# A change to a kernel

A Trainium2 kernel in raw Bass. Each change is traced through the code before it is run; then its result is given, and at the end why.

## The kernel

This version passes the check below.

~~~python
from contextlib import ExitStack
import concourse.bass as bass
from concourse import mybir
F32 = mybir.dt.float32
F16 = mybir.dt.float16
BF16 = mybir.dt.bfloat16
I32 = mybir.dt.int32
ALU = mybir.AluOpType
ACT = mybir.ActivationFunctionType
P = 128
QUAD = 32
PER_GRAM = P // QUAD
N_ONE_HOT = 6
TABLE_K = 8
ONE_HOT_ROWS = 2048
def plan_tables(vocab):
    least = min(vocab)
    small = [f for f in range(len(vocab)) if vocab[f] == least and least % TABLE_K == 0 and least < ONE_HOT_ROWS]
    skip = (len(small) - N_ONE_HOT) // 2
    one_hot = small[skip:skip + N_ONE_HOT]
    runs = []
    for f in range(len(vocab)):
        if f in one_hot:
            continue
        if runs and runs[-1][-1] == f - 1 and len(runs[-1]) < 4:
            runs[-1].append(f)
        else:
            runs.append([f])
    return one_hot, runs
def dlrm_tower_kernel(nc, bottom, ids, tables, w1, b1, w2, b2, w3, out):
    B, FEAT = ids.shape
    D = bottom.shape[1]
    N1, N2 = w1.shape[1], w2.shape[1]
    CHUNKS = B // P
    COLS = FEAT - 1
    TILES = -(-COLS // PER_GRAM)
    PACKED = 2
    HALF = QUAD // 2
    WHOLE_TILES = range(2 * PACKED, TILES)
    SHARED_TILES = range(PACKED, 2 * PACKED)
    assert 2 * PACKED * PER_GRAM <= HALF < FEAT
    GROUPS = P // PER_GRAM
    GSTEP = 128
    PER_UNIT = 8
    UNITS = GROUPS // PER_UNIT
    K1 = N1 // P
    PAIR_ROWS = FEAT * (FEAT - 1) // 2
    BANK = 512
    one_hot, runs = plan_tables([t.shape[0] for t in tables])
    RUNS = len(runs)
    EARLY_RUNS = min(N_ONE_HOT - 1, RUNS)
    slot = {f: i for i, f in enumerate(f for run in runs for f in run)}
    TBL_ROWS = tables[one_hot[0]].shape[0]
    TP = TBL_ROWS // TABLE_K
    TP16 = TP // 16 * 16
    def tile_rows(t):
        return min(PER_GRAM, COLS - PER_GRAM * t) * QUAD
    pt_order = [("ids", 0), ("ids", 1)]
    for n in range(N_ONE_HOT):
        pt_order += [("ids", n + 2)] * (n + 2 < N_ONE_HOT) + [(0, n - 1)] * (0 < n <= EARLY_RUNS)
    pt_order += [(c, i) for c in range(CHUNKS) for i in range(RUNS) if (c, i) >= (0, EARLY_RUNS)]
    with ExitStack() as ctx:
        def sb(name, shape, dt=F32):
            return ctx.enter_context(nc.sbuf_tensor(name, shape, dt))
        def ps(name, shape):
            return ctx.enter_context(nc.psum_tensor(name, shape, F32))
        def sem(name):
            return ctx.enter_context(nc.semaphore(name))
        ids_sb = sb("ids_sb", [P, CHUNKS * FEAT], I32)
        ids_h = sb("ids_h", [P, N_ONE_HOT, CHUNKS], F16)
        ids_b = sb("ids_b", [P, 2, B], F16)
        row_i = sb("row_i", [P, TABLE_K], I32)
        row_f = sb("row_f", [P, TABLE_K])
        tbl = sb("tbl", [P, N_ONE_HOT, TABLE_K, D])
        part1 = sb("part1", [P, 2, TABLE_K, D], BF16)
        part2 = sb("part2", [P, 2, TABLE_K, D], BF16)
        part3 = sb("part3", [P, 2, TABLE_K, D], BF16)
        rest = sb("rest", [P, 2, TABLE_K, D])
        hot = sb("hot", [P, 2, TABLE_K, B], BF16)
        rows = sb("rows", [P, 2, len(slot), D])
        ET = sb("ET", [P, CHUNKS, P, QUAD])
        Z = sb("Z", [P, 2, TILES, P])
        W1Z = sb("W1Z", [P, TILES, N1])
        W1A = sb("W1A", [P, N1])
        W1B = sb("W1B", [P, N1])
        W1AB = sb("W1AB", [P, N1])
        W2S = sb("W2S", [P, K1, N2])
        W3S = sb("W3S", [P, N2])
        b1_sb = sb("b1_sb", [P, N1])
        b2_sb = sb("b2_sb", [P, N2])
        ident = sb("ident", [P, P])
        ident_h = sb("ident_h", [P, P], F16)
        bot = sb("bot", [P, CHUNKS, D])
        botT = sb("botT", [P, CHUNKS, P])
        H1 = sb("H1", [P, N1])
        H1T = sb("H1T", [P, K1, P])
        H2 = sb("H2", [P, N2])
        prod = sb("prod", [P, N2])
        y = sb("y", [P, CHUNKS])
        pT = [ps(f"pT{i}", [P, BANK]) for i in range(2)]
        pG = [ps(f"pG{i}", [P, PER_UNIT * GSTEP]) for i in range(2)]
        pH = ps("pH", [P, N1])
        pF = ps("pF", [P, N2])
        ids_in = sem("ids_in")
        tbl_in = [sem(f"tbl_in_{n}") for n in range(N_ONE_HOT)]
        bot_in = sem("bot_in")
        w1ab_in = sem("w1ab_in")
        weights_in = sem("weights_in")
        w1z_in = sem("w1z_in")
        rows_in = [[sem(f"rows_in_{c}_{i}") for i in range(RUNS)] for c in range(CHUNKS)]
        ident_zero = sem("ident_zero")
        ident_done = sem("ident_done")
        ident_h_done = sem("ident_h_done")
        row_i_done = sem("row_i_done")
        row_f_done = sem("row_f_done")
        ids_h_done = sem("ids_h_done")
        ids_spread = sem("ids_spread")
        ids_b_done = sem("ids_b_done")
        part1_done = sem("part1_done")
        part2_done = sem("part2_done")
        part3_done = sem("part3_done")
        rest_done = sem("rest_done")
        hot_done = sem("hot_done")
        looked_up = sem("looked_up")
        lookup_moved = sem("lookup_moved")
        pads_done = sem("pads_done")
        w1z_zeroed = sem("w1z_zeroed")
        w1ab_done = sem("w1ab_done")
        bot_transposed = sem("bot_transposed")
        bot_moved = sem("bot_moved")
        transposed = sem("transposed")
        et_act = sem("et_act")
        et_dve = sem("et_dve")
        grams = sem("grams")
        z_act = sem("z_act")
        z_dve = sem("z_dve")
        packed = sem("packed")
        dense1 = sem("dense1")
        h1_done = sem("h1_done")
        h1_transposed = sem("h1_transposed")
        h1t_done = sem("h1t_done")
        dense2 = sem("dense2")
        h2_done = sem("h2_done")
        y_done = sem("y_done")
        out_done = sem("out_done")
        block = ctx.enter_context(nc.Block())
        def mover(i):
            return (et_dve, et_act)[i % 2]
        def moved_until(c, i):
            return c * len(range(i % 2, RUNS, 2)) + i // 2 + 1
        @block.sync
        def _(sp):
            sp.dma_start(ids_sb[:, :], ids.rearrange("(p c) f -> p (c f)", c=CHUNKS)).then_inc(ids_in, 16)
            for n, f in enumerate(one_hot):
                t = tables[f].rearrange("(p k) d -> p k d", k=TABLE_K)
                sp.dma_start(tbl[0:TP16, n, :, :], t[0:TP16, :, :]).then_inc(tbl_in[n], 16)
                sp.dma_start(tbl[TP16:TP, n, :, :], t[TP16:TP, :, :]).then_inc(tbl_in[n], 16)
                if n == 1:
                    sp.dma_start(bot[:, :, :], bottom.rearrange("(p c) d -> p c d", c=CHUNKS)).then_inc(bot_in, 16)
            sp.dma_start(W1A[:, :], w1[0:D, :]).then_inc(w1ab_in, 16)
            sp.dma_start(W1B[:, :], w1[D + PAIR_ROWS:D + PAIR_ROWS + D, :]).then_inc(w1ab_in, 16)
            sp.wait_ge(w1z_zeroed, 1)
            for f in range(1, FEAT):
                t, r = divmod(f - 1, PER_GRAM)
                to, row = (t + PACKED, QUAD * r + HALF) if t < PACKED else (t, QUAD * r)
                at = D + f * (f - 1) // 2
                sp.dma_start(W1Z[row:row + f, to, :], w1[at:at + f, :]).then_inc(w1z_in, 16)
            sp.dma_start(b1_sb[:, :], b1.rearrange("(a n) -> a n", a=1).to_broadcast([P, N1])).then_inc(weights_in, 16)
            sp.dma_start(b2_sb[:, :], b2.rearrange("(a n) -> a n", a=1).to_broadcast([P, N2])).then_inc(weights_in, 16)
            sp.dma_start(W2S[:, :, :], w2.rearrange("(k p) n -> p k n", p=P)).then_inc(weights_in, 16)
            sp.dma_start(W3S[:, :], w3.rearrange("n a -> a n").to_broadcast([P, N2])).then_inc(weights_in, 16)
            for c in range(CHUNKS):
                sp.wait_ge(z_dve, (c + 1) * UNITS)
                sp.wait_ge(z_act, (c + 1) * UNITS)
                for r in range(PER_GRAM):
                    sp.dma_start(Z[QUAD * r + HALF:QUAD * (r + 1), c % 2, PACKED:2 * PACKED, :],
                                 Z[QUAD * r:QUAD * r + HALF, c % 2, 0:PACKED, :]).then_inc(packed, 16)
            sp.wait_ge(y_done, CHUNKS)
            sp.dma_start(out.rearrange("(p c) a -> p (c a)", c=CHUNKS), y[:, :]).then_inc(out_done, 16)
            sp.wait_ge(out_done, 16)
        @block.gpsimd
        def _(pool):
            pool.wait_ge(ident_zero, 1)
            pool.affine_select(out=ident[:, :], in_=ident[:, :], compare_op=ALU.not_equal, fill=1.0,
                               base=0, pattern=[[-1, P]], channel_multiplier=1).then_inc(ident_done, 1)
            pool.iota(row_i[:, :], pattern=[[1, TABLE_K]], base=0, channel_multiplier=TABLE_K).then_inc(row_i_done, 1)
            pool.wait_ge(ids_in, 16)
            for c in range(CHUNKS):
                for i, run in enumerate(runs):
                    if c >= 2:
                        pool.wait_ge(transposed, (c - 2) * RUNS + i + 1)
                    for f in run:
                        pool.indirect_dma_start(
                            out=rows[:, c % 2, slot[f], :], out_offset=None, in_=tables[f][:, :],
                            in_offset=bass.IndirectOffsetOnAxis(ap=ids_sb[:, c * FEAT + f:c * FEAT + f + 1], axis=0),
                        ).then_inc(rows_in[c][i], 16)
        def move_run(engine_copy, eng, c, i):
            eng.wait_ge(transposed, c * RUNS + i + 1)
            f0, n = runs[i][0], len(runs[i])
            engine_copy(ET[:, c, :, f0:f0 + n].rearrange("d p f -> d f p"),
                        pT[pt_order.index((c, i)) % 2][:, 0:n * P].rearrange("d (f p) -> d f p", p=P)
                        ).then_inc(mover(i), 1)
        def move_gram(engine_copy, eng, c, u, half, moved):
            eng.wait_ge(grams, c * UNITS + u + 1)
            if c >= 2 and u == 0:
                eng.wait_ge(dense1, c - 1)
            src = pG[(c * UNITS + u) % 2][:, :].rearrange("m (j n) -> m j n", n=GSTEP)
            at = u * PER_UNIT * PER_GRAM
            for s in (2 * half, 2 * half + 1):
                for r in range(PER_GRAM):
                    n = len(range(r, COLS, PER_GRAM))
                    last = engine_copy(
                        Z[QUAD * r:QUAD * r + QUAD, c % 2, 0:n, at + s:at + PER_UNIT * PER_GRAM:PER_GRAM],
                        src[QUAD * s:QUAD * s + QUAD, :, COLS * s + r:COLS * s + COLS:PER_GRAM].rearrange("m j t -> m t j"))
            last.then_inc(moved, 1)
        @block.scalar
        def _(act):
            def ids_and_part1(n):
                act.wait_ge(ids_spread, n + 1)
                if n >= 2:
                    act.wait_ge(hot_done, n - 1)
                nc.scalar.copy(ids_b[:, n % 2, :], pT[pt_order.index(("ids", n)) % 2][:, :]).then_inc(ids_b_done, 1)
                act.wait_ge(tbl_in[n], 32)
                if n >= 2:
                    act.wait_ge(looked_up, n - 1)
                nc.scalar.copy(part1[0:TP, n % 2, :, :], tbl[0:TP, n, :, :]).then_inc(part1_done, 1)
            def move_lookup(n):
                act.wait_ge(looked_up, n + 1)
                nc.scalar.copy(ET[:, :, :, one_hot[n]].rearrange("d c p -> d (c p)"),
                               pG[n % 2][:, 0:B]).then_inc(lookup_moved, 1)
            ids_and_part1(0)
            for n in range(N_ONE_HOT):
                act.wait_ge(rest_done, n + 1)
                nc.scalar.copy(part2[0:TP, n % 2, :, :], rest[0:TP, n % 2, :, :]).then_inc(part2_done, 1)
                if n + 1 < N_ONE_HOT:
                    ids_and_part1(n + 1)
                if n:
                    move_lookup(n - 1)
                if n >= 2 and (n - 2) % 2 == 1 and n - 2 < EARLY_RUNS:
                    move_run(nc.scalar.copy, act, 0, n - 2)
                if n == 0:
                    nc.scalar.memzero(W1Z[:, PACKED:TILES, :]).then_inc(w1z_zeroed, 1)
                if n == 1:
                    nc.scalar.memzero(ET[:, :, :, FEAT:QUAD]).then_inc(pads_done, 1)
            move_lookup(N_ONE_HOT - 1)
            def relu_h1t(c):
                act.wait_ge(h1_transposed, c + 1)
                nc.scalar.activation(H1T[:, :, :].rearrange("n k p -> n (k p)"), pH[:, :], ACT.Relu).then_inc(h1t_done, 1)
            def runs_of(c, first):
                for i in range(first, RUNS):
                    if i % 2 == 1:
                        move_run(nc.scalar.copy, act, c, i)
            runs_of(0, max(N_ONE_HOT - 2, 0))
            for c in range(CHUNKS):
                for u in range(UNITS):
                    move_gram(nc.scalar.copy, act, c, u, 1, z_act)
                if c + 1 < CHUNKS:
                    runs_of(c + 1, 0)
                relu_h1t(c)
        @block.vector
        def _(dve):
            nc.vector.memset(ident[:, :], 0.0).then_inc(ident_zero, 1)
            dve.wait_ge(row_i_done, 1)
            nc.vector.tensor_copy(row_f[:, :], row_i[:, :]).then_inc(row_f_done, 1)
            dve.wait_ge(ident_done, 1)
            nc.vector.tensor_copy(ident_h[:, :], ident[:, :]).then_inc(ident_h_done, 1)
            dve.wait_ge(ids_in, 16)
            ids_cf = ids_sb[:, :].rearrange("p (c f) -> p c f", f=FEAT)
            for n, f in enumerate(one_hot):
                nc.vector.tensor_copy(ids_h[:, n, :], ids_cf[:, :, f]).then_inc(ids_h_done, 1)
            dve.wait_ge(row_f_done, 1)
            for n in range(N_ONE_HOT):
                dve.wait_ge(ids_b_done, n + 1)
                if n >= 2:
                    dve.wait_ge(looked_up, n - 1)
                for k in range(TABLE_K):
                    last = nc.vector.tensor_scalar(hot[0:TP, n % 2, k, :], ids_b[0:TP, n % 2, :], row_f[0:TP, k:k + 1],
                                                   None, ALU.is_equal)
                last.then_inc(hot_done, 1)
                dve.wait_ge(part1_done, n + 1)
                if n >= 2:
                    dve.wait_ge(part2_done, n - 1)
                nc.vector.tensor_tensor(rest[0:TP, n % 2, :, :], tbl[0:TP, n, :, :], part1[0:TP, n % 2, :, :],
                                        ALU.subtract).then_inc(rest_done, 1)
                if n == 3:
                    dve.wait_ge(w1ab_in, 32)
                    nc.vector.tensor_tensor(W1AB[:, :], W1A[:, :], W1B[:, :], ALU.add).then_inc(w1ab_done, 1)
                if n == 2:
                    dve.wait_ge(bot_transposed, 1)
                    nc.vector.tensor_copy(botT[:, :, :].rearrange("d c p -> d (c p)"), pH[:, :]).then_inc(bot_moved, 1)
                dve.wait_ge(part2_done, n + 1)
                dve.wait_ge(rest_done, n + 1)
                nc.vector.tensor_tensor(part3[0:TP, n % 2, :, :], rest[0:TP, n % 2, :, :], part2[0:TP, n % 2, :, :],
                                        ALU.subtract).then_inc(part3_done, 1)
                if n >= 2 and (n - 2) % 2 == 0 and n - 2 < EARLY_RUNS:
                    move_run(nc.vector.tensor_copy, dve, 0, n - 2)
            def bias_h1(c):
                dve.wait_ge(dense1, c + 1)
                if c == 0:
                    dve.wait_ge(weights_in, 4 * 16)
                if c:
                    dve.wait_ge(h1_transposed, c)
                nc.vector.tensor_tensor(H1[:, :], pH[:, :], b1_sb[:, :], ALU.add).then_inc(h1_done, 1)
            def dense3(c):
                dve.wait_ge(dense2, c + 1)
                nc.vector.tensor_tensor(H2[:, :], pF[:, :], b2_sb[:, :], ALU.add).then_inc(h2_done, 1)
                dve.wait_ge(h2_done, c + 1)
                nc.vector.scalar_tensor_tensor(out=prod[:, :], in0=H2[:, :], scalar=0.0, in1=W3S[:, :],
                                               op0=ALU.max, op1=ALU.mult, accum_out=y[:, c:c + 1]).then_inc(y_done, 1)
            def runs_of(c, first):
                for i in range(first, RUNS):
                    if i % 2 == 0:
                        move_run(nc.vector.tensor_copy, dve, c, i)
            runs_of(0, max(N_ONE_HOT - 2, 0))
            for c in range(CHUNKS):
                for u in range(UNITS):
                    move_gram(nc.vector.tensor_copy, dve, c, u, 0, z_dve)
                if c:
                    dense3(c - 1)
                if c + 1 < CHUNKS:
                    runs_of(c + 1, 0)
                bias_h1(c)
            dense3(CHUNKS - 1)
        @block.tensor
        def _(pe):
            def free_pt(use):
                k = pt_order.index(use)
                if k >= 2:
                    before = pt_order[k - 2]
                    if before[0] == "ids":
                        pe.wait_ge(ids_b_done, before[1] + 1)
                    else:
                        pe.wait_ge(mover(before[1]), moved_until(*before))
                return pT[k % 2]
            def spread_ids(n):
                pe.wait_ge(ids_h_done, n + 1)
                bank = free_pt(("ids", n))
                for c in range(CHUNKS):
                    last = nc.tensor.matmul(bank[:, c * P:(c + 1) * P], ids_h[:, n, c:c + 1].to_broadcast([P, P]),
                                            ident_h[:, :], start=True, stop=True)
                last.then_inc(ids_spread, 1)
            def transpose_run(c, i):
                pe.wait_ge(rows_in[c][i], 16 * len(runs[i]))
                bank = free_pt((c, i))
                for x, f in enumerate(runs[i]):
                    last = nc.tensor.transpose(bank[:, x * P:(x + 1) * P], rows[:, c % 2, slot[f], :], ident[:, :])
                last.then_inc(transposed, 1)
            def transpose_h1(c):
                pe.wait_ge(h1_done, c + 1)
                for k in range(K1):
                    last = nc.tensor.transpose(pH[:, k * P:(k + 1) * P], H1[:, k * P:(k + 1) * P], ident[:, :])
                last.then_inc(h1_transposed, 1)
            def dense_layer2(c):
                pe.wait_ge(h1t_done, c + 1)
                if c:
                    pe.wait_ge(h2_done, c)
                for k in range(K1):
                    last = nc.tensor.matmul(pF[:, :], H1T[:, k, :], W2S[:, k, :], start=k == 0, stop=k == K1 - 1)
                last.then_inc(dense2, 1)
            pe.wait_ge(ident_h_done, 1)
            spread_ids(0)
            spread_ids(1)
            for n in range(N_ONE_HOT):
                if n == 1:
                    pe.wait_ge(bot_in, 16)
                    for c in range(CHUNKS):
                        last = nc.tensor.transpose(pH[:, c * P:(c + 1) * P], bot[:, c, :], ident[:, :])
                    last.then_inc(bot_transposed, 1)
                if n >= 2:
                    pe.wait_ge(lookup_moved, n - 1)
                pe.wait_ge(hot_done, n + 1)
                for x, (part, done) in enumerate(((part1, part1_done), (part2, part2_done), (part3, part3_done))):
                    pe.wait_ge(done, n + 1)
                    for k in range(TABLE_K):
                        last = nc.tensor.matmul(pG[n % 2][:, 0:B], part[0:TP, n % 2, k, :], hot[0:TP, n % 2, k, :],
                                                start=x == 0 and k == 0, stop=x == 2 and k == TABLE_K - 1)
                last.then_inc(looked_up, 1)
                if n + 2 < N_ONE_HOT:
                    spread_ids(n + 2)
                if 0 < n <= EARLY_RUNS:
                    transpose_run(0, n - 1)
            for i in range(EARLY_RUNS, RUNS):
                transpose_run(0, i)
            pe.wait_ge(lookup_moved, N_ONE_HOT)
            pe.wait_ge(pads_done, 1)
            for c in range(CHUNKS):
                for i in range(max(RUNS - 2, 0), RUNS):
                    pe.wait_ge(mover(i), moved_until(c, i))
                for u in range(UNITS):
                    k = c * UNITS + u
                    if k >= 2:
                        pe.wait_ge(z_dve, k - 1)
                        pe.wait_ge(z_act, k - 1)
                    for j in range(PER_UNIT):
                        s0 = PER_GRAM * (u * PER_UNIT + j)
                        last = nc.tensor.matmul(pG[k % 2][:, j * GSTEP:j * GSTEP + PER_GRAM * COLS],
                                                ET[:, c, s0:s0 + PER_GRAM, :],
                                                ET[:, c, s0:s0 + PER_GRAM, 1:FEAT], start=True, stop=True)
                    last.then_inc(grams, 1)
                if c == 0:
                    pe.wait_ge(bot_moved, 1)
                    pe.wait_ge(w1ab_done, 1)
                    pe.wait_ge(w1z_in, 16 * COLS)
                    pe.wait_ge(weights_in, 4 * 16)
                else:
                    dense_layer2(c - 1)
                nc.tensor.matmul(pH[:, :], botT[:, c, :], W1AB[:, :], start=True, stop=False)
                pe.wait_ge(z_dve, (c + 1) * UNITS)
                pe.wait_ge(z_act, (c + 1) * UNITS)
                tiles = [*WHOLE_TILES, *SHARED_TILES]
                for x, t in enumerate(tiles):
                    if t == SHARED_TILES[0]:
                        pe.wait_ge(packed, 16 * PER_GRAM * (c + 1))
                    k = tile_rows(t)
                    last = nc.tensor.matmul(pH[:, :], Z[0:k, c % 2, t, :], W1Z[0:k, t, :], start=False,
                                            stop=t == tiles[-1])
                    if c + 1 < CHUNKS and t != tiles[-1]:
                        transpose_run(c + 1, x)
                last.then_inc(dense1, 1)
                if c + 1 < CHUNKS:
                    for i in range(len(tiles) - 1, RUNS):
                        transpose_run(c + 1, i)
                transpose_h1(c)
            dense_layer2(CHUNKS - 1)
def kernel(**inputs):
    import numpy as np
    import concourse.bacc as bacc
    from concourse.bass_utils import run_bass_kernel_spmd
    n_tables = sum(name.startswith("tbl_") for name in inputs)
    names = ["r_bottom_mlp_out", "ids"] + [f"tbl_{i}" for i in range(n_tables)] + ["W_top1", "b_top1", "W_top2", "b_top2", "W_top3"]
    nc = bacc.Bacc("TRN2", target_bir_lowering=False, num_devices=1)
    arrays, aps = {}, {}
    for name in names:
        a = np.ascontiguousarray(inputs[name])
        arrays[f"in_{name}"] = a
        aps[name] = nc.dram_tensor(f"in_{name}", a.shape, mybir.dt.from_np(a.dtype), kind="ExternalInput").ap()
    out = nc.dram_tensor("out_y", (inputs["ids"].shape[0], 1), F32, kind="ExternalOutput").ap()
    dlrm_tower_kernel(nc, aps["r_bottom_mlp_out"], aps["ids"], [aps[f"tbl_{i}"] for i in range(n_tables)],
                      aps["W_top1"], aps["b_top1"], aps["W_top2"], aps["b_top2"], aps["W_top3"], out)
    r = run_bass_kernel_spmd(nc, [arrays], core_ids=[0])
    return r.results[0]["out_y"]
~~~

## The check

Each version is built for the chip and then run in the instruction-level simulator with its race detector on. The run must end, and the outputs must be finite and agree with the reference within bounds. A version can fail by a data race, a semaphore race, a deadlock, NaN or inf, wrong values, a read of memory that it has not written, or a refusal by the build. The simulator fills memory that was never written with NaN and refuses most reads of bytes that still belong to an earlier tile. The race detector takes semaphore waits and drains, with what follows from them, as order. Queue order serves between TensorE's matmuls and transposes, except in the row-tile case below; on another engine it does not order a compute instruction's write after an earlier compute instruction's read, whatever the distance. It also counts as data races, when nothing orders them, two engines on one PSUM bank and 32-partition quadrant, reads included; two matmuls from different row tiles of one tiling mode into one bank and quadrant; and two Pool instructions in which different Q7 cores both read or both write the same 16 partitions, the cores being counted from each operand's start partition. A wait on an engine's compute instruction covers its earlier compute instructions. Most reads of SBUF or PSUM bytes last written under another tensor's name are refused, padding included.

## Change 1, to the kernel above

~~~diff
--- before.py
+++ after.py
@@ -1,4 +1,5 @@
 from contextlib import ExitStack
+from itertools import combinations
 import concourse.bass as bass
 from concourse import mybir
 F32 = mybir.dt.float32
@@ -10,23 +11,24 @@
 P = 128
 QUAD = 32
 PER_GRAM = P // QUAD
-N_ONE_HOT = 6
+N_ONE_HOT = 5
 TABLE_K = 8
 ONE_HOT_ROWS = 2048
 def plan_tables(vocab):
     least = min(vocab)
     small = [f for f in range(len(vocab)) if vocab[f] == least and least % TABLE_K == 0 and least < ONE_HOT_ROWS]
-    skip = (len(small) - N_ONE_HOT) // 2
-    one_hot = small[skip:skip + N_ONE_HOT]
-    runs = []
-    for f in range(len(vocab)):
-        if f in one_hot:
-            continue
-        if runs and runs[-1][-1] == f - 1 and len(runs[-1]) < 4:
-            runs[-1].append(f)
-        else:
-            runs.append([f])
-    return one_hot, runs
+    def runs_without(one_hot):
+        runs = []
+        for f in range(len(vocab)):
+            if f in one_hot:
+                continue
+            if runs and runs[-1][-1] == f - 1 and len(runs[-1]) < 4:
+                runs[-1].append(f)
+            else:
+                runs.append([f])
+        return runs
+    one_hot = min(combinations(small, N_ONE_HOT), key=lambda fs: len(runs_without(fs)))
+    return one_hot, runs_without(one_hot)
 def dlrm_tower_kernel(nc, bottom, ids, tables, w1, b1, w2, b2, w3, out):
     B, FEAT = ids.shape
     D = bottom.shape[1]
@@ -53,8 +55,10 @@
     TBL_ROWS = tables[one_hot[0]].shape[0]
     TP = TBL_ROWS // TABLE_K
     TP16 = TP // 16 * 16
+    BIAS_ROW = (COLS - PER_GRAM * (TILES - 1)) * QUAD
+    assert 0 < BIAS_ROW < P
     def tile_rows(t):
-        return min(PER_GRAM, COLS - PER_GRAM * t) * QUAD
+        return P if t < TILES - 1 else BIAS_ROW + 1
     pt_order = [("ids", 0), ("ids", 1)]
     for n in range(N_ONE_HOT):
         pt_order += [("ids", n + 2)] * (n + 2 < N_ONE_HOT) + [(0, n - 1)] * (0 < n <= EARLY_RUNS)
@@ -86,20 +90,18 @@
         W1AB = sb("W1AB", [P, N1])
         W2S = sb("W2S", [P, K1, N2])
         W3S = sb("W3S", [P, N2])
-        b1_sb = sb("b1_sb", [P, N1])
         b2_sb = sb("b2_sb", [P, N2])
         ident = sb("ident", [P, P])
         ident_h = sb("ident_h", [P, P], F16)
         bot = sb("bot", [P, CHUNKS, D])
         botT = sb("botT", [P, CHUNKS, P])
-        H1 = sb("H1", [P, N1])
         H1T = sb("H1T", [P, K1, P])
         H2 = sb("H2", [P, N2])
         prod = sb("prod", [P, N2])
         y = sb("y", [P, CHUNKS])
         pT = [ps(f"pT{i}", [P, BANK]) for i in range(2)]
         pG = [ps(f"pG{i}", [P, PER_UNIT * GSTEP]) for i in range(2)]
-        pH = ps("pH", [P, N1])
+        pH = ps("pH", [P, K1 * P])
         pF = ps("pF", [P, N2])
         ids_in = sem("ids_in")
         tbl_in = [sem(f"tbl_in_{n}") for n in range(N_ONE_HOT)]
@@ -136,9 +138,8 @@
         z_dve = sem("z_dve")
         packed = sem("packed")
         dense1 = sem("dense1")
+        ones_done = sem("ones_done")
         h1_done = sem("h1_done")
-        h1_transposed = sem("h1_transposed")
-        h1t_done = sem("h1t_done")
         dense2 = sem("dense2")
         h2_done = sem("h2_done")
         y_done = sem("y_done")
@@ -165,7 +166,7 @@
                 to, row = (t + PACKED, QUAD * r + HALF) if t < PACKED else (t, QUAD * r)
                 at = D + f * (f - 1) // 2
                 sp.dma_start(W1Z[row:row + f, to, :], w1[at:at + f, :]).then_inc(w1z_in, 16)
-            sp.dma_start(b1_sb[:, :], b1.rearrange("(a n) -> a n", a=1).to_broadcast([P, N1])).then_inc(weights_in, 16)
+            sp.dma_start(W1Z[BIAS_ROW:BIAS_ROW + 1, TILES - 1, :], b1.rearrange("(a n) -> a n", a=1)).then_inc(w1z_in, 16)
             sp.dma_start(b2_sb[:, :], b2.rearrange("(a n) -> a n", a=1).to_broadcast([P, N2])).then_inc(weights_in, 16)
             sp.dma_start(W2S[:, :, :], w2.rearrange("(k p) n -> p k n", p=P)).then_inc(weights_in, 16)
             sp.dma_start(W3S[:, :], w3.rearrange("n a -> a n").to_broadcast([P, N2])).then_inc(weights_in, 16)
@@ -218,7 +219,7 @@
             def ids_and_part1(n):
                 act.wait_ge(ids_spread, n + 1)
                 if n >= 2:
-                    act.wait_ge(hot_done, n - 1)
+                    act.wait_ge(hot_done, (n - 1) * TABLE_K)
                 nc.scalar.copy(ids_b[:, n % 2, :], pT[pt_order.index(("ids", n)) % 2][:, :]).then_inc(ids_b_done, 1)
                 act.wait_ge(tbl_in[n], 32)
                 if n >= 2:
@@ -243,9 +244,9 @@
                 if n == 1:
                     nc.scalar.memzero(ET[:, :, :, FEAT:QUAD]).then_inc(pads_done, 1)
             move_lookup(N_ONE_HOT - 1)
-            def relu_h1t(c):
-                act.wait_ge(h1_transposed, c + 1)
-                nc.scalar.activation(H1T[:, :, :].rearrange("n k p -> n (k p)"), pH[:, :], ACT.Relu).then_inc(h1t_done, 1)
+            def relu_h1(c):
+                act.wait_ge(dense1, c + 1)
+                nc.scalar.activation(H1T[:, :, :].rearrange("n k p -> n (k p)"), pH[:, :], ACT.Relu).then_inc(h1_done, 1)
             def runs_of(c, first):
                 for i in range(first, RUNS):
                     if i % 2 == 1:
@@ -256,10 +257,11 @@
                     move_gram(nc.scalar.copy, act, c, u, 1, z_act)
                 if c + 1 < CHUNKS:
                     runs_of(c + 1, 0)
-                relu_h1t(c)
+                relu_h1(c)
         @block.vector
         def _(dve):
             nc.vector.memset(ident[:, :], 0.0).then_inc(ident_zero, 1)
+            nc.vector.memset(Z[BIAS_ROW:BIAS_ROW + 1, :, TILES - 1, :], 1.0).then_inc(ones_done, 1)
             dve.wait_ge(row_i_done, 1)
             nc.vector.tensor_copy(row_f[:, :], row_i[:, :]).then_inc(row_f_done, 1)
             dve.wait_ge(ident_done, 1)
@@ -274,9 +276,8 @@
                 if n >= 2:
                     dve.wait_ge(looked_up, n - 1)
                 for k in range(TABLE_K):
-                    last = nc.vector.tensor_scalar(hot[0:TP, n % 2, k, :], ids_b[0:TP, n % 2, :], row_f[0:TP, k:k + 1],
-                                                   None, ALU.is_equal)
-                last.then_inc(hot_done, 1)
+                    nc.vector.tensor_scalar(hot[0:TP, n % 2, k, :], ids_b[0:TP, n % 2, :], row_f[0:TP, k:k + 1],
+                                            None, ALU.is_equal).then_inc(hot_done, 1)
                 dve.wait_ge(part1_done, n + 1)
                 if n >= 2:
                     dve.wait_ge(part2_done, n - 1)
@@ -294,15 +295,12 @@
                                         ALU.subtract).then_inc(part3_done, 1)
                 if n >= 2 and (n - 2) % 2 == 0 and n - 2 < EARLY_RUNS:
                     move_run(nc.vector.tensor_copy, dve, 0, n - 2)
-            def bias_h1(c):
-                dve.wait_ge(dense1, c + 1)
-                if c == 0:
-                    dve.wait_ge(weights_in, 4 * 16)
-                if c:
-                    dve.wait_ge(h1_transposed, c)
-                nc.vector.tensor_tensor(H1[:, :], pH[:, :], b1_sb[:, :], ALU.add).then_inc(h1_done, 1)
             def dense3(c):
                 dve.wait_ge(dense2, c + 1)
+                if c == 0:
+                    dve.wait_ge(weights_in, 3 * 16)
+                if c:
+                    dve.wait_ge(y_done, c)
                 nc.vector.tensor_tensor(H2[:, :], pF[:, :], b2_sb[:, :], ALU.add).then_inc(h2_done, 1)
                 dve.wait_ge(h2_done, c + 1)
                 nc.vector.scalar_tensor_tensor(out=prod[:, :], in0=H2[:, :], scalar=0.0, in1=W3S[:, :],
@@ -319,7 +317,6 @@
                     dense3(c - 1)
                 if c + 1 < CHUNKS:
                     runs_of(c + 1, 0)
-                bias_h1(c)
             dense3(CHUNKS - 1)
         @block.tensor
         def _(pe):
@@ -345,13 +342,8 @@
                 for x, f in enumerate(runs[i]):
                     last = nc.tensor.transpose(bank[:, x * P:(x + 1) * P], rows[:, c % 2, slot[f], :], ident[:, :])
                 last.then_inc(transposed, 1)
-            def transpose_h1(c):
+            def dense_layer2(c):
                 pe.wait_ge(h1_done, c + 1)
-                for k in range(K1):
-                    last = nc.tensor.transpose(pH[:, k * P:(k + 1) * P], H1[:, k * P:(k + 1) * P], ident[:, :])
-                last.then_inc(h1_transposed, 1)
-            def dense_layer2(c):
-                pe.wait_ge(h1t_done, c + 1)
                 if c:
                     pe.wait_ge(h2_done, c)
                 for k in range(K1):
@@ -368,10 +360,11 @@
                     last.then_inc(bot_transposed, 1)
                 if n >= 2:
                     pe.wait_ge(lookup_moved, n - 1)
-                pe.wait_ge(hot_done, n + 1)
                 for x, (part, done) in enumerate(((part1, part1_done), (part2, part2_done), (part3, part3_done))):
                     pe.wait_ge(done, n + 1)
                     for k in range(TABLE_K):
+                        if x == 0:
+                            pe.wait_ge(hot_done, n * TABLE_K + k + 1)
                         last = nc.tensor.matmul(pG[n % 2][:, 0:B], part[0:TP, n % 2, k, :], hot[0:TP, n % 2, k, :],
                                                 start=x == 0 and k == 0, stop=x == 2 and k == TABLE_K - 1)
                 last.then_inc(looked_up, 1)
@@ -383,6 +376,11 @@
                 transpose_run(0, i)
             pe.wait_ge(lookup_moved, N_ONE_HOT)
             pe.wait_ge(pads_done, 1)
+            def dense_layer1(c, weights, acts, first=False, last=False):
+                for k in range(K1):
+                    done = nc.tensor.matmul(pH[:, k * P:(k + 1) * P], weights[:, k * P:(k + 1) * P], acts,
+                                            start=first and k == 0, stop=last, skip_group_check=True)
+                return done
             for c in range(CHUNKS):
                 for i in range(max(RUNS - 2, 0), RUNS):
                     pe.wait_ge(mover(i), moved_until(c, i))
@@ -399,28 +397,28 @@
                     last.then_inc(grams, 1)
                 if c == 0:
                     pe.wait_ge(bot_moved, 1)
+                    pe.wait_ge(ones_done, 1)
                     pe.wait_ge(w1ab_done, 1)
-                    pe.wait_ge(w1z_in, 16 * COLS)
-                    pe.wait_ge(weights_in, 4 * 16)
+                    pe.wait_ge(w1z_in, 16 * (COLS + 1))
+                    pe.wait_ge(weights_in, 3 * 16)
                 else:
                     dense_layer2(c - 1)
-                nc.tensor.matmul(pH[:, :], botT[:, c, :], W1AB[:, :], start=True, stop=False)
+                dense_layer1(c, W1AB, botT[:, c, :], first=True)
                 pe.wait_ge(z_dve, (c + 1) * UNITS)
                 pe.wait_ge(z_act, (c + 1) * UNITS)
                 tiles = [*WHOLE_TILES, *SHARED_TILES]
-                for x, t in enumerate(tiles):
+                at = 0
+                for t in tiles:
                     if t == SHARED_TILES[0]:
                         pe.wait_ge(packed, 16 * PER_GRAM * (c + 1))
                     k = tile_rows(t)
-                    last = nc.tensor.matmul(pH[:, :], Z[0:k, c % 2, t, :], W1Z[0:k, t, :], start=False,
-                                            stop=t == tiles[-1])
+                    done = dense_layer1(c, W1Z[0:k, t, :], Z[0:k, c % 2, t, :], last=t == tiles[-1])
                     if c + 1 < CHUNKS and t != tiles[-1]:
-                        transpose_run(c + 1, x)
-                last.then_inc(dense1, 1)
-                if c + 1 < CHUNKS:
-                    for i in range(len(tiles) - 1, RUNS):
-                        transpose_run(c + 1, i)
-                transpose_h1(c)
+                        upto = RUNS if t == tiles[-2] else at + 1
+                        for i in range(at, upto):
+                            transpose_run(c + 1, i)
+                        at = upto
+                done.then_inc(dense1, 1)
             dense_layer2(CHUNKS - 1)
 def kernel(**inputs):
     import numpy as np
~~~

### Trace

1. Hunks in order.
- `combinations` import; `N_ONE_HOT` 6 to 5; `plan_tables` picks the five tables that give the fewest runs.
- `BIAS_ROW` is new; `tile_rows` gives `P`, or `BIAS_ROW + 1` for the last tile.
- `b1_sb`, `H1`, `h1_transposed` and `h1t_done` go; `pH` becomes `[P, K1 * P]`; `ones_done` is new.
- SP: `b1` goes to `W1Z[BIAS_ROW, TILES - 1]` on `w1z_in`.
- ACT: the `hot_done` wait is scaled by `TABLE_K`; `relu_h1` waits on `dense1` and raises `h1_done`.
- DVE: memset of `Z[BIAS_ROW, :, TILES - 1, :]`; `hot_done` per `k`; `bias_h1` goes; `dense3` gains waits on `weights_in` and `y_done`.
- PE: `transpose_h1` goes; `dense_layer2` waits on `h1_done`; `hot_done` waited per `k`; `dense_layer1` swaps operands; new counts; `transpose_run(c + 1, i)` moves before `dense1`.

2. Shapes. `setup_inputs` is not printed. `pT[...][:, :]` (512 columns) is copied to `ids_b[:, n % 2, :]`, so B = 512 and CHUNKS = 4. The old `botT` copy reads all of `pH`, so N1 = 512 and K1 = 4; `K1 * P` is 512, one bank. UNITS = 4, EARLY_RUNS is at most 4. FEAT lies in 17..32 and the vocabulary is not printed, so RUNS cannot be formed. For FEAT = 26: COLS = 25, TILES = 7, BIAS_ROW = 32; for FEAT = 27, BIAS_ROW = 64. The assert fails only if COLS is a multiple of 4, which the printed lines do not settle.

3. The ones row. Does `move_gram` overwrite it? Row block `r` writes tiles `0:n`, `n = len(range(r, COLS, PER_GRAM))`. With COLS = 25, r = 0 gives 7 and r = 1 gives 6, so tile 6 is written on partitions 0..31 only and partition 32 keeps 1.0. The packing DMA writes tiles 2:4. The memset covers both slots, starts at a multiple of 32, and uses the name `Z`. Its neighbours on DVE touch `ident` and `row_f`. `pe.wait_ge(ones_done, 1)` precedes the first read.

4. The bias weight. `memzero(W1Z[:, PACKED:TILES, :])` precedes it through `sp.wait_ge(w1z_zeroed, 1)`. For f = 25: t = 6, r = 0, rows 0:25, apart from row 32. `w1z_in` receives COLS + 1 DMAs and PE waits for `16 * (COLS + 1)`, the full total. `weights_in` keeps three DMAs, 48, and both waiters use `3 * 16`. The last tile contracts 33 rows: Z rows 0..31 come from `move_gram`, row 32 is ones, and W1Z rows 25..31 are zero. Middle tiles hold four features, so `P` equals the old value.

5. Accumulation in `pH`. Do four column groups in one bank spoil each other? `start=first and k == 0` flags one matmul, whose output has 128 partitions. The Trainium skill, "PSUM — Partial Sum Buffer", states that this clears the written-bits of the whole bank on the quadrants written, and that groups on disjoint columns may leave the flag to the first matmul. So k = 1..3 overwrite, and later tiles add. `stop=last` has no effect on the bits. The interleaved transposes go to `pT`. The output is `weights.T @ acts`, layout `n (k p)`, which `H1T` expects.

6. Row tiles. The last tile's matmul starts at partition 0, as do all others into `pH`, so no second row position writes the bank. Both operands start at partition 0 and have equal height.

7. Waits lost with `bias_h1` and `transpose_h1`. Does `dense_layer1(c, first=True)` overwrite `pH` under `relu_h1(c - 1)`? `dense_layer2(c - 1)` comes first and waits `h1_done >= c`; for c = 0 `bot_moved` covers the DVE read. ACT reads `pH` after `dense1 >= c + 1`, raised on the last matmul; matmuls complete in program order per the same page. Does `relu_h1(c)` overwrite `H1T` under `dense_layer2(c - 1)`? Those matmuls precede the one that raises `dense1`. For `H2` and `prod`: `dense3(c)` now waits `y_done >= c`, which orders both writes after the previous chunk. `pF` keeps `h2_done >= c`.

8. `hot_done`. Lookup n raises it from 8n + 1 to 8n + 8. PE waits `n * 8 + k + 1`: 1 for (0, 0), 20 for (2, 3), 40 for (4, 7), the total. ACT at n = 2 waits 8, the end of the reads of `ids_b` slot 0; at n = 4 it waits 24, the end of lookup 2. One engine increments, so each count names one instruction.

9. Five lookups, EARLY_RUNS = 4. `pt_order`: ids0, ids1, ids2, ids3, (0,0), ids4, (0,1), (0,2), (0,3), (0,4). PE issues ids2 at n = 0, ids3 and (0,0) at n = 1, ids4 and (0,1) at n = 2, (0,2) at n = 3, (0,3) at n = 4: the same order. Moves: DVE takes run 0 at n = 2 and run 2 at n = 4, ACT run 1 at n = 3, `runs_of(0, 3)` the rest; each run moves once, in rising order. Cycle? (0,1) waits `ids_b_done`? No: it sits at index 6, two after (0,0), and waits `et_dve >= 1`, given at the end of DVE's n = 2, which needs only `transposed >= 1` and `looked_up >= 1`. (0,2) needs `ids_b_done >= 5`: ACT's `ids_and_part1(4)` needs `rest_done >= 4`, which needs `looked_up >= 2`, met. (0,3) needs ACT's run 1 move, behind `looked_up >= 3`, met. Bank use: ids4 in bank 1 is read while PE writes (0,1) in bank 0. The n == 3 `W1AB` add still runs.

10. The moved transposes. With TILES = 7, `tiles` = [4, 5, 6, 2, 3]: runs 0, 1, 2 follow tiles 4, 5, 6, and runs 3..RUNS-1 follow tile 2. Five removed tables from about 26 leave at least six runs, so indices stay inside RUNS and each run is issued once in order. Do they deadlock ahead of `dense1`? Run i waits on the move of run i - 2. ACT does `runs_of(c + 1, 0)` before `relu_h1(c)`, with no wait on `dense1` between. DVE does `dense3(c - 1)` first, needing `dense2 >= c`, issued earlier by PE, and `y_done >= c - 1`, its own. Pool's gather for chunk c + 1 needs chunk c - 1's transposes, already issued. `packed` needs only `z_dve` and `z_act`. `move_gram`'s `dense1 >= c - 1` still frees the `Z` slot, and SP's packing write follows from it.

11. Space. `rows` gains 2 × D × 4 bytes, while `tbl` loses a table and `b1_sb` and `H1` go. PSUM stays at 2 + 4 + 1 + 1 banks. The `rows_in` semaphores change by four per run.

12. Weighing. No step led to a failure. The riskiest new access is the four-group accumulation in `pH`, closed by `start=first and k == 0`; next is the reuse of `pH`, closed by `pe.wait_ge(h1_done, c + 1)`. The unprinted FEAT and the builder's handling of `skip_group_check` remain open. The version is expected to pass.

Verdict before the run: it passes the check (chance of passing: 77 in 100).

### Result

The version passed the check.

## Why change 1 passed

A near version failed with a data race:

~~~text
PsumBankConflict: PSUM bank conflict (core 0): Activation READ(pH) and the earlier DVE READ(pH) both use PSUM bank 6, partitions 0-31, and nothing orders them: the earlier instruction is DVE instruction #102 and engine Activation is only synchronized with DVE instructions through #99.
Prior Instruction I-787 : DVE TensorScalarPtr out=[dt.float32@H1T_set+384:[[512, 128], [1, 128]]] in=[dt.float32@pH_set+384:[[512, 128], [1, 128]], dt.float32@b1T_set+3:[[4, 128], [1, 1]], 0] op0=AluOpType.add reverse0=False op1=AluOpType.max reverse1=False apply_transpose=False is_tensor_scalar_addr=False is_scalar_tensor_tensor=False is_tensor_tensor_scan=False negate_second_output=False  update:S[h1_dve]++1
[cut]
~~~

From that version to this one (the hunks that bear on the fault; 9 others are left out):

~~~diff
--- before.py
+++ after.py
@@ -252,7 +247,5 @@
             def relu_h1(c):
                 act.wait_ge(dense1, c + 1)
-                for k in range(0, K1, 2):
-                    last = nc.scalar.activation(H1T[:, k, :], pH[:, k * P:(k + 1) * P], ACT.Relu, bias=b1T[:, k:k + 1])
-                last.then_inc(h1_act, 1)
+                nc.scalar.activation(H1T[:, :, :].rearrange("n k p -> n (k p)"), pH[:, :], ACT.Relu).then_inc(h1_done, 1)
             def runs_of(c, first):
                 for i in range(first, RUNS):
@@ -305,14 +296,10 @@
                 if n >= 2 and (n - 2) % 2 == 0 and n - 2 < EARLY_RUNS:
                     move_run(nc.vector.tensor_copy, dve, 0, n - 2)
-            def relu_h1(c):
-                dve.wait_ge(dense1, c + 1)
-                for k in range(1, K1, 2):
-                    last = nc.vector.tensor_scalar(H1T[:, k, :], pH[:, k * P:(k + 1) * P], b1T[:, k:k + 1], 0.0,
-                                                   ALU.add, ALU.max)
-                last.then_inc(h1_dve, 1)
             def dense3(c):
                 dve.wait_ge(dense2, c + 1)
                 if c == 0:
                     dve.wait_ge(weights_in, 3 * 16)
+                if c:
+                    dve.wait_ge(y_done, c)
                 nc.vector.tensor_tensor(H2[:, :], pF[:, :], b2_sb[:, :], ALU.add).then_inc(h2_done, 1)
                 dve.wait_ge(h2_done, c + 1)
@@ -331,5 +318,4 @@
                 if c + 1 < CHUNKS:
                     runs_of(c + 1, 0)
-                relu_h1(c)
             dense3(CHUNKS - 1)
         @block.tensor
@@ -358,6 +344,5 @@
                 last.then_inc(transposed, 1)
             def dense_layer2(c):
-                pe.wait_ge(h1_act, c + 1)
-                pe.wait_ge(h1_dve, c + 1)
+                pe.wait_ge(h1_done, c + 1)
                 if c:
                     pe.wait_ge(h2_done, c)
~~~

After the change `pH` is one bank, `K1 * P` = 512 fp32 columns, and the first layer's result leaves it through a single instruction: `relu_h1` on ScalarE reads `pH[:, :]` after `act.wait_ge(dense1, c + 1)`. That works because `b1` is added inside the matmul, through the ones row of `Z`. The other accesses are ordered around this read. `pe.wait_ge(h1_done, c + 1)` in `dense_layer2` holds back the next chunk's write. VectorE's `botT` copy precedes the read through `bot_moved` and then `dense1`.

The near version split the evacuation: ScalarE took `range(0, K1, 2)`, VectorE `range(1, K1, 2)`. Both waited on `dense1`, neither on the other; `h1_act` and `h1_dve` were waited on by TensorE. The message names I-787, VectorE's read at `pH_set+384` (k = 3) that raises `h1_dve`, against an Activation read in bank 6, likely one of the `ACT.Relu` reads at k = 0 or 2.

The rule comes from the message, and the Trainium skill, "PSUM — Partial Sum Buffer", agrees: two engines on one bank and quadrant collide, reads against reads and disjoint columns included. Neither version's behaviour on the chip is shown: not run.

The trace in hindsight. Step 7 decided it, ordering `dense_layer1`'s writes to `pH` and `relu_h1`'s reads of it; step 5 closed the four-group accumulation. Step 7 did not name the single reader of the first layer's result in `pH` as the protection.

Step 9 is false in "needs only `transposed >= 1` and `looked_up >= 1`": DVE's n = 2 also waits for `ids_b_done`, `part1_done`, `part2_done` and `rest_done` at 3, and `bot_transposed >= 1`. All can be met before (0,1), so the finding stands.

Steps 3, 4 and 10 rested on a guessed FEAT = 26. The pass settles that `0 < BIAS_ROW < P` holds and that `skip_group_check=True` builds. The message confirms 512 columns and K1 = 4.

To carry over. When a change alters who evacuates a matmul result, list every engine that reads that PSUM bank and look for a wait between each pair that shares a 32-partition quadrant. A shared wait on the producer does not order two readers, even on disjoint columns.
